# A change to a kernel

A Trainium2 kernel in raw Bass. Each change is traced through the code before it is run; then its result is given, and at the end why.

## The inputs

From the reference program:

~~~python
kernel_name = 'mk_adj_resnorm_d4_adj_256_a24c0c'
~~~

The reference program's inputs, by name, type and shape:

~~~text
x: float32 [4096, 256]
adj: int32 [4096, 4096]
L0_gnn_W: float32 [4, 256, 64]
L0_gnn_a: float32 [4, 128, 1]
L1_gnn_W: float32 [256, 256]
L1_gnn_a1: float32 [64]
L1_gnn_a2: float32 [64]
L2_gnn_W: float32 [256, 256]
L2_gnn_a_src: float32 [256, 1]
L2_gnn_a_dst: float32 [256, 1]
L2_gnn_W_bcdt: float32 [256, 384]
L2_gnn_b_bcdt: float32 [384]
L2_gnn_abp_w: float32 [128, 256]
L2_gnn_abp_b: float32 [256]
L2_gnn_cp_w: float32 [128, 1]
L2_gnn_cp_b: float32 [1]
L2_gnn_W_hz: float32 [256, 1024]
L2_gnn_b_hz: float32 [1024]
L2_gnn_out_w: float32 [512, 256]
L2_gnn_out_b: float32 [256]
L2_gnn_fe1_w: float32 [256, 512]
L2_gnn_fe1_b: float32 [512]
L2_gnn_fe_ln_g: float32 [512]
L2_gnn_fe_ln_b: float32 [512]
L2_gnn_fe2_w: float32 [512, 256]
L2_gnn_fe2_b: float32 [256]
L2_gnn_A: float32 [128]
L2_gnn_D: float32 [1]
L2_gnn_g1_w: float32 [512, 512]
L2_gnn_g1_b: float32 [512]
L2_gnn_g_ln_g: float32 [512]
L2_gnn_g_ln_b: float32 [512]
L2_gnn_g2_w: float32 [512, 256]
L2_gnn_g2_b: float32 [256]
L2_gnn_ln_g: float32 [256]
L2_gnn_ln_b: float32 [256]
L3_gnn_W: float32 [256, 256]
L3_gnn_b: float32 [256]
L3_gnn_a: float32 [256, 1]
~~~

## The kernel

This version passes the check below. Parts that the changes do not touch are left out, as marked.

~~~python
from contextlib import ExitStack
import concourse.bass as bass
from concourse import mybir
ds = bass.ds
ALU = mybir.AluOpType
ACT = mybir.ActivationFunctionType
AX = mybir.AxisListType
RMAX = bass.bass_isa.ReduceOp.max
F32 = mybir.dt.float32
BF16 = mybir.dt.bfloat16
FP8 = mybir.dt.float8e4
U8 = mybir.dt.uint8
U32 = mybir.dt.uint32
I32 = mybir.dt.int32
P = 128
N = 4096
F = 256
T = N // P
QT = 4
QUADS = T // QT
H = 4
# ... lines 22 to 24 left out
KW = PARTS * C
GT = 4
GI = GT * P
NG = N // GI
BITS = 8
Q = T // BITS
WORDS = GI // 4
ONE = 0x40404040
BIG = 2.0 ** 60
SLOPES = (0.01, 0.2, 0.2)
EPS = 1e-5
CHUNK = 8
# ... lines 37 to 43 stand in the diff
EI = ET * P
EG = T // ET
# ... lines 46 to 51 stand in the diff
def first_values_before(l):
    return sum(2 * FIRST_CHUNKS for m in TURN if m < l)
B2 = 1.0 - SLOPES[2]
# ... lines 55 to 68 left out
class Chain:
    def __init__(self, sem):
        self.sem, self.start, self.local, self.base = sem, 0, 0, 0
    def enter(self, i, per):
        self.base, self.per, self.local = self.start + i * per, per, 0
    def settle(self):
        self.start += self.local
        self.base, self.local = self.start, 0
    def leave(self, trips):
        assert self.local == self.per, (self.local, self.per)
        self.start += trips * self.per
        self.base, self.local = self.start, 0
    def next(self):
        self.local += 1
        return self.base + self.local
def gnn_kernel(nc, A, out, last_layer=3):
    with ExitStack() as ctx:
        def sb(name, shape, dt=F32):
            return ctx.enter_context(nc.sbuf_tensor(name, shape, dt))
        def sem(name):
            return ctx.enter_context(nc.semaphore(name))
        packed = sb("packed", [P, Q, N // 4], U32)
# ... lines 91 to 93 left out
        values = sb("values", [P, 2, T, 2 * KW], BF16)
# ... lines 95 to 101 left out
        arena = sb("arena", [P, T * F])
        weights = sb("weights", [P, 2, F + 2 * H])
        avec = sb("avec", [P, 2, F])
        bvec = sb("bvec", [P, F])
        scores = sb("scores", [P, 2 * H, T])
        kscores = sb("kscores", [P, H, T])
        kpass = sb("kpass", [P, 2, T])
        emul = sb("emul", [P, 2, H, T])
        cmul = sb("cmul", [P, 2, H, T])
        zrow = sb("zrow", [P, 3, H, T])
        smax = sb("smax", [P, 2, H])
        srcT = sb("srcT", [P, P])
# ... lines 114 to 120 stand in the diff
        minus_half, minus_one = exponents[:, 0:1], exponents[:, 1:1 + GT].unsqueeze(2)
        credits = sb("credits", [P, 16])
# ... lines 123 to 129 stand in the diff
        xT = tiles_room[:, 0:QT * F]
        vtmp_dve = tiles_room[:, QT * F:QT * F + CHUNK * 2 * C].rearrange("p (a n c) -> p a n c", a=2, c=C)
        ex = [vroom[:, i * QT * F:(i + 1) * QT * F].rearrange("p (t f) -> p t f", t=QT) for i in range(3)]
# ... lines 133 to 197 left out
        bank = [ctx.enter_context(nc.psum_tensor(f"bank{i}", [P, 512], F32)) for i in range(8)]
        ps_a, ps_b, ps_c, ps_d = (bank[i][:, :] for i in (5, 6, 7, 4))
        ps_o1 = [(ps_b, ps_c), (bank[0][:, :], bank[1][:, :])]
        ps_o3 = [(ps_a, ps_c), (bank[0][:, :], bank[1][:, :])]
        ps_o4 = [ps_a, bank[0][:, :]]
        ps_3T, ps_3h = [bank[2][:, :], bank[3][:, :]], [ps_d, ps_b]
        src_dram = [nc.dram_tensor(f"src_dram{l}", [H * T, P], F32)[:, :] for l in range(3)]
# ... lines 205 to 214 stand in the diff
        s_elulow = sem("elu_low")
        s_eluadd = sem("elu_added")
        s_eluexp = sem("elu_exp")
# ... lines 218 to 223 left out
        s_h = sem("h_made")
# ... lines 225 to 227 left out
        s_src = sem("src_transposed")
# ... lines 229 to 236 left out
        s_vals = sem("values_made")
        s_srow = [sem("srow_loaded0"), sem("srow_loaded1")]
        s_above = sem("above_made")
        s_sides = sem("sides_made")
        s_unit = sem("unit_multiplied")
        s_sums = sem("sums_made")
        s_quot = sem("quotients_made")
        s_out = sem("out_stored")
        s_kpass = sem("pass_scores_made")
        class E:
            pass
        E.weights, E.rows, E.last_row = sem("e_weights_loaded"), sem("e_rows_loaded"), sem("e_ln_b_loaded")
# ... lines 249 to 251 left out
        E.slice, E.bank, E.raw = sem("e_slice_multiplied"), sem("e_bank_done"), sem("e_bank_copied")
# ... lines 253 to 268 left out
        SUMS = NG * H + 1
        @block.sync
        def _(sp):
            def load_vector(dst, src):
                sp.dma_start(dst, src.partition_broadcast(P)).then_inc(s_w, 16)
            def load_weights(l):
                if l == 0:
                    for k in range(2):
                        sp.dma_start(weights[:, k, 0:F].rearrange("p (h d) -> p h d", h=H),
                                     A["L0_gnn_W"][:, k * P:(k + 1) * P, :].rearrange("h p d -> p h d"))\
                            .then_inc(s_w, 16)
                    for s in range(2):
                        for hd in range(H):
                            load_vector(avec[:, s, hd * D:(hd + 1) * D], A["L0_gnn_a"][hd, s * D:(s + 1) * D, 0])
                    return
                sp.dma_start(weights[:, :, 0:F], A[f"L{l}_gnn_W"].rearrange("(k p) f -> p k f", p=P))\
                    .then_inc(s_w, 16)
                if l == 1:
                    for s, name in enumerate(("L1_gnn_a1", "L1_gnn_a2")):
                        for hd in range(H):
                            load_vector(avec[:, s, hd * D:(hd + 1) * D], A[name])
                elif l == 2:
                    load_vector(avec[:, 0, :], A["L2_gnn_a_src"][:, 0])
                    load_vector(avec[:, 1, :], A["L2_gnn_a_dst"][:, 0])
                else:
# ... lines 294 to 300 stand in the diff
                sp.wait_ge(s_src, l + 1)
                sp.dma_start(src_dram[l], srcT[:, :]).then_inc(s_srcst, 16)
                sp.wait_ge(s_srcst, 16 * (l + 1))
                flat = src_dram[l].rearrange("a b -> (a b)")
                def load(slot, grp):
                    sp.dma_start(srow[:, slot, :], flat[ds(grp * GI, GI)].partition_broadcast(P))\
                        .then_inc(s_srow[slot], 16)
                def load_next(gg, slot):
                    sp.wait_ge(s_above, (gg * 2 + (l * H * NG + slot - 1)) * BITS)
                    load(slot, gg * 2 + slot)
                if l == 2:
                    load(0, 0)
                    load(1, 1)
                    for g in range(2, NG):
# ... lines 315 to 330 stand in the diff
            def e_matrices():
                sp.wait_ge(s_packed, T + CREDIT)
                bcdt = A["L2_gnn_W_bcdt"].rearrange("(k p) f -> p k f", p=P)
                sp.dma_start(m_bdtc[:, :, 0:SD], bcdt[:, :, 0:SD]).then_inc(E.weights, 16)
                sp.dma_start(m_bdtc[:, :, SD:2 * SD], bcdt[:, :, 2 * SD:3 * SD]).then_inc(E.weights, 16)
                for name, m in (("fe1_w", m_fe1), ("W_hz", m_hz), ("fe2_w", m_fe2), ("out_w", m_out),
                                ("g1_w", m_g1)):
                    sp.dma_start(m, A[f"L2_gnn_{name}"].rearrange("(k p) f -> p k f", p=P)).then_inc(E.weights, 16)
                sp.dma_start(m_abp, A["L2_gnn_abp_w"]).then_inc(E.weights, 16)
            def e_rows():
                sp.wait_ge(s_unit, (H + H - 1) * UNITS + CREDIT)
                sp.dma_start(m_g2, A["L2_gnn_g2_w"].rearrange("(k p) f -> p k f", p=P)).then_inc(E.weights, 16)
                sp.dma_start(w_c, A["L2_gnn_W_bcdt"].rearrange("(k p) f -> p k f", p=P)[:, :, SD:2 * SD])\
                    .then_inc(E.rows, 16)
                for dst, src in ((row_A, A["L2_gnn_A"]), (row_cp, A["L2_gnn_cp_w"][:, 0]),
# ... lines 346 to 351 left out
                    sp.dma_start(dst, src.partition_broadcast(P)).then_inc(E.rows, 16)
                for name, c in (("abp_b", c_abp), ("b_hz", c_hz), ("fe_ln_g", ln_full[:, 0:4]),
                                ("fe_ln_b", ln_full[:, 4:8]), ("g_ln_g", ln_full[:, 8:12]),
                                ("g_ln_b", ln_full[:, 12:16])):
                    sp.dma_start(c, A[f"L2_gnn_{name}"].rearrange("(c p) -> p c", p=P),
# ... lines 357 to 375 stand in the diff
                    sp.wait_ge(s_exps, 3)
                    sp.dma_start(row["ln_b"], A["L2_gnn_ln_b"].partition_broadcast(P)).then_inc(E.last_row, 16)
                    score_rows(2)
                    sp.wait_ge(E.uT, 4 * EG)
# ... lines 380 to 382 left out
            with sp.Fori(0, QUADS) as q:
                sp.wait_ge(s_xmade, q * QT + (T * NORMS[4] + QT))
                sp.dma_start(out[ds(q * (QT * P), QT * P), :].rearrange("(t p) f -> p t f", p=P),
                             x[:, ds(q * QT, QT), :]).then_inc(s_out, 16)
            sp.wait_ge(s_out, 16 * QUADS)
        loaded_weights = [16 * 10, 16 * 19, 16 * 22, 16 * 25]
        E_WEIGHTS, E_ROWS = 16 * 9, 16 * 20
        def value_parts(eng, chain, vtmp, l, kind, j0, n, p, slot):
            big, rest = vtmp[:, 0, 0:n, :], vtmp[:, 1, 0:n, :]
            factor, hd = (emul[:, kind, p:p + 1], p) if l < 3 else (emul[:, 0, 1:2], 2 * p + kind)
            e = factor[:, :, ds(j0, n)].rearrange("p a n -> p n a")
            part = [values[:, slot, ds(j0, n), kind * KW + i * C:kind * KW + (i + 1) * C] for i in range(PARTS)]
            eng.tensor_copy(big[:, :, D:C], e)
            eng.tensor_tensor(big[:, :, 0:D], h[:, ds(j0, n), hd * D:(hd + 1) * D],
                              e.to_broadcast([P, n, D]), ALU.mult).then_inc(chain.sem, 1)
            eng.wait_ge(chain.sem, chain.next())
            eng.nop(nofuse=True)
            eng.tensor_copy(part[0], big).then_inc(chain.sem, 1)
            eng.wait_ge(chain.sem, chain.next())
            eng.nop(nofuse=True)
            eng.tensor_tensor(rest, big, part[0], ALU.subtract).then_inc(chain.sem, 1)
            eng.wait_ge(chain.sem, chain.next())
            eng.nop(nofuse=True)
            eng.tensor_copy(part[1], rest).then_inc(chain.sem, 1)
            eng.wait_ge(chain.sem, chain.next())
            eng.nop(nofuse=True)
            return eng.tensor_tensor(part[2], rest, part[1], ALU.subtract)
# ... lines 410 to 419 left out
        def _(pool):
            chain = Chain(s_pool)
            pool.memset(exponents[:, 1:1 + GT], -1.0)
            for i, signal in enumerate((s_quot, s_quot)):
                pool.memset(credits[:, 12 + i:13 + i], 0.0).then_inc(signal, 1)
# ... lines 425 to 435 left out
            def make_rstd(l, q, st=lnst):
                pool.wait_ge(s_var, q + (NORMS[l] * QUADS + 1))
                pool.nop(nofuse=True)
                pool.tensor_scalar(st[:, :, 8:9], st[:, :, 7:8], EPS, None, ALU.add).then_inc(s_pool, 1)
                pool.wait_ge(s_pool, chain.next())
                pool.tensor_tensor(st[:, :, 9:10], st[:, :, 8:9],
# ... lines 442 to 456 stand in the diff
                if l < 3:
                    c = [cmul[:, s, p:p + 1, ds(g * GT, GT)].rearrange("p a n -> p n a")
                         .to_broadcast([P, GT, C]) for s in range(2)]
                    pool.tensor_tensor(quot[:, 0], sums[:, par, :, 0, :], c[0], ALU.mult)
                    pool.tensor_tensor(quot[:, 1], sums[:, par, :, 1, :], c[1], ALU.mult)\
                        .then_inc(s_pool, 1)
                    pool.wait_ge(s_pool, chain.next())
                    pool.nop(nofuse=True)
                    pool.tensor_tensor(quot[:, 2], quot[:, 0], quot[:, 1], ALU.add).then_inc(s_pool, 1)
                    pool.wait_ge(s_pool, chain.next())
                    pool.nop(nofuse=True)
                    total, inverse = quot[:, 2], quot[:, 0, :, 0:1]
                    pool.tensor_tensor(inverse, total[:, :, D:C], minus_one, ALU.pow)\
                        .then_inc(s_pool, 1)
                    pool.wait_ge(s_pool, chain.next())
                    pool.nop(nofuse=True)
                    done = pool.tensor_tensor(dst, total[:, :, 0:D], inverse.to_broadcast([P, GT, D]), ALU.mult)
                    done.then_inc(s_quot, 1)
                    return
                total = sums[:, par]
                least, inverse = (quot[:, i, :, 0:2].unsqueeze(3) for i in range(2))
                pool.tensor_scalar(least, total[:, :, :, D:C], 2e-38, None, ALU.max).then_inc(s_pool, 1)
                pool.wait_ge(s_pool, chain.next())
                pool.nop(nofuse=True)
                pool.tensor_tensor(quot[:, 1, :, 0:2], quot[:, 0, :, 0:2], minus_one.to_broadcast([P, GT, 2]), ALU.pow)\
                    .then_inc(s_pool, 1)
                pool.wait_ge(s_pool, chain.next())
# ... lines 484 to 507 stand in the diff
                        for par in range(2):
                            g = gg * 2 + par
# ... lines 510 to 538 left out
            def dense2():
# ... lines 540 to 554 left out
                def parts(j):
# ... lines 556 to 558 left out
                    at, b = (j % 2) * ET, j // (EG - 1)
# ... lines 560 to 614 left out
        def _(act):
            def copy_quad_xT(l, q):
                for half in range(2):
                    act.wait_ge(s_xtps, q * 2 + (l * 2 * QUADS + half + 2))
                    act.activation(xT[:, 2 * half:2 * half + 2].rearrange("p t k n -> p (t k n)"), bank[half][:, :],
                                   ACT.Copy).then_inc(s_xt, 1)
# ... lines 621 to 632 left out
            def stats(l):
                if l < 3:
                    act.wait_ge(s_srcps, l + 1)
                    act.activation(srcT[:, :], bank[4][:, 0:P], ACT.Copy).then_inc(s_src, 1)
# ... lines 637 to 647 left out
            def first_cast(l, u, i):
                for kind, (vtmp, _, _, part) in enumerate(first_tiles(l, u)):
# ... lines 650 to 659 stand in the diff
                        last = act.activation(above[:, k % 2, q, :], srow[:, par, :], ACT.Relu, scale=BIG,
                                              bias=kpass[:, p % 2, k * Q + q:k * Q + q + 1], saturate=False)
# ... lines 662 to 668 stand in the diff
                    for k in range(BITS):
                        above_of(k, range(Q))
                    return
                for k in range(0, BITS, 2):
# ... lines 673 to 684 left out
                        above_of(k + 1, (2, 3))
                    else:
# ... lines 687 to 700 stand in the diff
                for u in range(BITS // 2):
                    for i in range(2):
# ... lines 703 to 861 left out
            for l in range(last_layer + 1):
                if l == 3:
                    dense2()
                if l == 1:
                    for q in range(3):
# ... lines 867 to 875 stand in the diff
                    attention(l)
                elif l == 3:
# ... lines 878 to 884 left out
        def _(pe):
            def dense(l, q):
                for half in range(2):
                    for i in (2 * half, 2 * half + 1):
                        if l > 0:
                            pe.wait_ge(s_xmade, q * QT + (NORMS[l] * T + i + 1))
# ... lines 891 to 894 left out
                pe.wait_ge(s_h, q * QT + (l * T + 1))
                width = F + 2 * H
                for i in range(QT):
                    pe.wait_ge(s_xt, q * 2 + (l * 2 * QUADS + i // 2 + 1))
                    for k in range(2):
# ... lines 900 to 923 stand in the diff
                    pe.wait_ge(s_sides, at * BITS + (TURN[l] * H * UNITS + k + 1 + CREDIT))
                    pe.nop(nofuse=True)
                    for q in range(Q):
                        v = values[:, slot, k * Q + q, :]
                        start, final = (k == 0 and q == 0), (k == BITS - 1 and q == Q - 1)
                        for it in range(GT):
                            acc = bank[GT * par + it]
                            rows = slice(it * P, (it + 1) * P)
                            if l < 3:
                                pe.matmul(acc[:, 0:KW], pos[:, k % 2, q, :].bitcast(FP8)[:, rows], v[:, 0:KW],
                                          start=start, stop=final, skip_group_check=True)
                                last = pe.matmul(acc[:, KW:2 * KW], neg[:, k % 2, q, :].bitcast(FP8)[:, rows],
                                                 v[:, KW:2 * KW], start=False, stop=final, skip_group_check=True)
                            else:
# ... lines 938 to 967 stand in the diff
                def product(dst, lhsT, rhs):
                    for k in range(len(lhsT)):
                        last = pe.matmul(dst, lhsT[k], rhs[k], start=(k == 0), stop=(k == len(lhsT) - 1))
                    return last
                def rows(m, t):
# ... lines 973 to 975 left out
                def across(ps, tiles, made):
# ... lines 977 to 980 left out
                    last.then_inc(made, 1)
# ... lines 982 to 1011 left out
                def comb(j):
                    at, b = (j % 2) * ET, j // (EG - 1)
# ... lines 1014 to 1160 left out
            for i, signal in enumerate((s_unit, s_unit, s_packmm, s_packmm, s_xtps)):
                pe.transpose(bank[i][:, 0:P], ident[:, :], ident[:, :]).then_inc(signal, 1)
            for l in range(last_layer + 1):
                if l == 3:
                    dense2()
                if l < 3:
                    pe.wait_ge(s_wfix, l + 1)
# ... lines 1168 to 1174 stand in the diff
                    attention(l)
            if last_layer == 2:
                dense2()
# ... lines 1178 to 1213 stand in the diff
                if l == 1:
                    dve.wait_ge(s_eluexp, q + 1)
                    dve.scalar_tensor_tensor(out=ex[q % 3], in0=ex[q % 3], scalar=-1.0, in1=hq, op0=ALU.add,
                                             op1=ALU.max).then_inc(s_dve, 1)
                    dve.wait_ge(s_dve, chain.next())
                    dve.tensor_tensor(xq, xq, ex[q % 3], ALU.add).then_inc(s_eluadd, 1)
                    dve.wait_ge(s_eluadd, q + 1)
                else:
                    dve.tensor_tensor(xq, xq, hq, ALU.add).then_inc(s_dve, 1)
# ... lines 1223 to 1322 left out
            def stats(l):
# ... lines 1324 to 1342 left out
                dve.tensor_tensor(z, src, top, ALU.add).then_inc(s_dve, 1)
                dve.wait_ge(s_dve, chain.next())
                dve.tensor_scalar(az, z, SLOPES[l], None, ALU.mult).then_inc(s_dve, 1)
# ... lines 1346 to 1350 left out
                dve.tensor_scalar(kscores[:, :, :], dst, BIG, None, ALU.mult).then_inc(s_shift, 1)
                chain.settle()
                dve.wait_ge(s_exps, l + 1)
            def sum_parts(l, half, slot, it):
                parts = bank[GT * half + it][:, 0:2 * KW].rearrange("p (k a c) -> p k c a", k=2, a=PARTS)
# ... lines 1356 to 1362 stand in the diff
                    last = sum_parts(l, half, slot, it)
                last.then_inc(s_sums, 1)
            LINKS = {0: 2 * BITS, 1: 2 * BITS, 3: 0}
            def output_norm(q, k):
                xq, hq = (m[:, ds(q * QT, QT), :] for m in (x, h))
                if k == 2:
                    dve.wait_ge(s_quot, q + (2 * H * NG + (PASSES[3] - 1) * NG + 1 + CREDIT))
                    dve.tensor_tensor(xq, xq, hq, ALU.add).then_inc(s_dve, 1)
# ... lines 1371 to 1382 left out
                elif k in (6, 7):
                    dve.wait_ge(s_rstd, q + (NORMS[4] * QUADS + 1))
                    for i in (0, 1) if k == 6 else (2, 3):
# ... lines 1386 to 1392 stand in the diff
                    chain.enter(norm, 2)
                for k in range(BITS):
# ... lines 1395 to 1401 stand in the diff
                        first_products(l, k // 2)
                    if l == 3:
                        dve.wait_ge(s_unit, unit - 1 + CREDIT)
                        dve.tensor_scalar(edge[:, r], words, shift[0], ONE, shift[1], ALU.bitwise_and)\
                            .then_inc(s_sides, 1)
# ... lines 1407 to 1410 left out
                    else:
# ... lines 1412 to 1416 left out
                        dve.wait_ge(s_above, unit + 1)
                        dve.wait_ge(s_unit, unit - 1 + CREDIT)
                        dve.tensor_tensor(pos[:, r], edge[:, r], above[:, r].bitcast(U32), ALU.bitwise_and)\
                            .then_inc(s_dve, 1)
                        if first and k % 2 == 0:
# ... lines 1422 to 1440 stand in the diff
                with dve.Fori(first, NG // 2) as gg:
                    for par in range(2):
# ... lines 1443 to 1467 stand in the diff
                        one_pass(l, p)
                    chain.leave(H * NG)
# ... lines 1470 to 1482 left out
            def dense2():
# ... lines 1484 to 1494 left out
                def norm(n, rstd_made, tile, st, signal):
# ... lines 1496 to 1526 left out
                def hs2_of(i):
# ... lines 1528 to 1530 left out
                    made = hs2[:, i % 2]
# ... lines 1532 to 1565 left out
                def tanh_scores(r):
# ... lines 1567 to 1570 left out
                    made = dve.tensor_reduce(scores3[:, 0, r * ET:(r + 1) * ET], low3[r % 2], AX.X, ALU.add)
# ... lines 1572 to 1649 left out
                fused_norm(EG - 3)
                g_in(EG - 2, 0)
# ... lines 1652 to 1658 stand in the diff
                g_in(EG - 1, 0)
                tanh_scores(0)
# ... lines 1661 to 1696 left out
            for i, signal in enumerate((s_sides, s_sides, s_h, s_packed, s_packed)):
                dve.memset(credits[:, 3 + i:4 + i], 0.0).then_inc(signal, 1)
            for it in range(GT):
                dve.memset(bank[it][:, :], 0.0)
                last = dve.memset(bank[GT + it][:, :], 0.0)
            last.then_inc(s_const, 1)
            dve.memset(credits[:, 2:3], 0.0).then_inc(s_sums, 1)
# ... lines 1704 to 1715 stand in the diff
                    stats2()
                else:
                    stats(l)
# ... lines 1719 to 1723 left out
def kernel(**inputs):
# ... lines 1725 to 1730 left out
    for name, a in inputs.items():
        a = _np.ascontiguousarray(a)
        arrays[f"in_{name}_dram"] = a
        args[name] = nc.dram_tensor(f"in_{name}_dram", a.shape, _mybir.dt.from_np(a.dtype),
                                    kind="ExternalInput").ap()
# ... lines 1736 to 1739 left out
~~~

## The check

Each version is built for the chip and then run in the instruction-level simulator with its race detector on. The run must end, and the outputs must be finite and agree with the reference within bounds. A version can fail by a data race, a semaphore race, a deadlock, NaN or inf, wrong values, a read of memory that it has not written, or a refusal by the build. The simulator fills memory that was never written with NaN and refuses most reads of bytes that still belong to an earlier tile.

## Change 1, to the kernel above

~~~diff
--- before.py
+++ after.py
@@ -37,7 +37,6 @@
 FIRST_CHUNKS = T // CHUNK
 UNITS = NG * BITS
 PACKED_FIRST = QUADS
-PACKING = (T - PACKED_FIRST) // GT
 DI = 512
 SD = 128
 ET = 2
@@ -46,6 +45,14 @@
 CREDIT = 2
 NORMS = {1: 0, 2: 1, 4: 2}
 TURN = {0: 0, 1: 1, 3: 2}
+FRONT = [(0, 0), (0, 1), (0, 2), (0, 3), (0, 4), (1, 0), (0, 5), (0, 6), (0, 7), (1, 1)]
+PACKS = 3
+PACKING = (T - PACKED_FIRST) // PACKS
+def packs_of(at):
+    return range(PACKED_FIRST + at * PACKS, PACKED_FIRST + (at + 1) * PACKS) if at < PACKING else ()
+def packed_before(at):
+    return PACKED_FIRST + min(at, PACKING) * PACKS
+assert all(packed_before(at) >= (g + 1) * GT for at, (p, g) in enumerate(FRONT)) and packed_before(PACKING) == T
 PASSES = {0: H, 1: H, 3: H // 2}
 def values_before(l):
     return sum((H - 1) * NG for m in TURN if m < l)
@@ -114,7 +121,7 @@
         sums = sb("sums", [P, 2, GT, 2, C])
         quot = sb("quot", [P, 3, GT, C])
         vtmp_pool = sb("vtmp_pool", [P, 2, CHUNK, C])
-        prod = vtmp_pool[:, 0].rearrange("p n c -> p (n c)")[:, 0:2 * F].rearrange("p (s f) -> p s f", s=2)
+        prod = zrow[:, :, :, :].rearrange("p a h t -> p (a h t)")[:, 0:F]
         lnst2 = sb("lnst", [P, 2, QT, 16])
         lnst = lnst2[:, 0]
         exponents = sb("exponents", [P, 1 + GT])
@@ -123,7 +130,7 @@
         ident = sb("ident", [P, P])
         powers = sb("powers", [P, BITS, P], BF16)
         adj_in = arena[:, 0:4096].bitcast(I32).rearrange("p (s n) -> p s n", s=2)
-        adj_bf = arena[:, 4096:6144].bitcast(BF16).rearrange("p (s n) -> p s n", s=2)
+        adj_bf = arena[:, 4096:8192].bitcast(BF16).rearrange("p (t s n) -> p t s n", t=2, s=2)
         packed_bytes = packed[:, :, :].bitcast(U8)
         vroom = values[:, :, :, :].rearrange("p s t c -> p (s t c)").bitcast(F32)
         tiles_room = vroom[:, T * KW:]
@@ -205,10 +212,12 @@
         s_x = sem("x_loaded")
         s_w = sem("weights_loaded")
         s_wfix = sem("weights_fixed")
+        s_fold = sem("weights_times_a")
         s_adj = [sem("adj_loaded0"), sem("adj_loaded1")]
         s_adjbf = sem("adj_is_bf16")
         s_packmm = sem("pack_matmul")
         s_packed = sem("packed_stored")
+        s_banksum = sem("bank_summed")
         s_const = sem("constants_made")
         s_dve = sem("dve_chain")
         s_pool = sem("pool_chain")
@@ -294,7 +303,8 @@
                     load_vector(bvec[:, :], A["L3_gnn_b"])
             def load_adj(t):
                 for half in range(2):
-                    sp.wait_ge(s_adjbf, t * 2 + (half - 1))
+                    if t > 0:
+                        sp.wait_ge(s_adjbf, t * 2 + (half - 1))
                     sp.dma_start(adj_in[:, half, :], A["adj"][ds(t * P, P), half * 2048:(half + 1) * 2048])\
                         .then_inc(s_adj[half], 16)
             def score_rows(l):
@@ -315,16 +325,19 @@
                         sp.wait_ge(E.relu, (g - 1) * (BITS * Q))
                         load(g % 2, g)
                     return
-                first = 0
+                load(0, 0)
+                load(1, NG * FRONT[1][0] + FRONT[1][1] if l == 0 else 1)
+                first = 1
                 if l == 0:
-                    load(0, 0)
-                    load(1, 1)
-                    with sp.Fori(0, PACKING // 2) as gg:
-                        for slot in range(2):
-                            for i in range(GT):
-                                load_adj(gg * (2 * GT) + (PACKED_FIRST + slot * GT + i))
-                            load_next(gg + 1, slot)
-                    first = 1 + PACKING // 2
+                    for at in range(1, len(FRONT) - 1):
+                        for t in packs_of(at - 1):
+                            if t > PACKED_FIRST:
+                                load_adj(t)
+                        p, g = FRONT[at + 1]
+                        sp.wait_ge(s_above, at * BITS)
+                        load((at + 1) % 2, p * NG + g)
+                    first = len(FRONT) // 2
+                load_weights(l + 1)
                 with sp.Fori(first, H * NG // 2) as gg:
                     for slot in range(2):
                         load_next(gg, slot)
@@ -357,19 +370,16 @@
                                  allow_slow_non_contiguous=True).then_inc(E.rows, 16)
             sp.dma_start(x[:, :, :], A["x"].rearrange("(t p) f -> p t f", p=P)).then_inc(s_x, 16)
             load_weights(0)
-            for half in range(2):
-                sp.dma_start(adj_in[:, half, :], A["adj"][0:P, half * 2048:(half + 1) * 2048])\
-                    .then_inc(s_adj[half], 16)
-            with sp.Fori(1, PACKED_FIRST) as t:
+            for t in range(PACKED_FIRST + 1):
                 load_adj(t)
             for l in range(4):
                 if l == 1:
                     e_matrices()
                 if l < 2:
                     score_rows(l)
-                if l < min(3, last_layer):
-                    sp.wait_ge(s_h, T * (l + 1) + 1)
-                    load_weights(l + 1)
+                if l == 2:
+                    sp.wait_ge(s_h, T * 3 + 1)
+                    load_weights(3)
                 if l == 1:
                     e_rows()
                 if l == 2:
@@ -442,15 +452,15 @@
                                    minus_half.unsqueeze(2).to_broadcast([P, QT, 1]), ALU.pow)\
                     .then_inc(s_rstd, 1)
             def rstd_of_quads(l):
-                for q in range(QUADS):
+                for q in range(1, QUADS):
                     make_rstd(l, q, lnst2[:, q % 2])
                 chain.settle()
             def global_max(l):
                 n = H if l < 2 else 1
                 pool.wait_ge(s_pmax, l + 1)
                 pool.partition_all_reduce(smax[:, 1, 0:n], smax[:, 0, 0:n], P, RMAX).then_inc(s_max, 1)
-            def quotient(l, p, g, par):
-                pool.wait_ge(s_sums, p * NG + g + (TURN[l] * SUMS + 3))
+            def quotient(l, p, g, par, at=None):
+                pool.wait_ge(s_sums, (p * NG + g if at is None else at) + (TURN[l] * SUMS + 3))
                 pool.nop(nofuse=True)
                 width = F // PASSES[l]
                 dst = h[:, ds(g * GT, GT), p * width:(p + 1) * width]
@@ -484,24 +494,46 @@
                 pool.nop(nofuse=True)
                 pool.tensor_tensor(dst.rearrange("p t (k d) -> p t k d", k=2), total[:, :, :, 0:D],
                                    inverse.to_broadcast([P, GT, 2, D]), ALU.mult).then_inc(s_quot, 1)
+            def values_of(l, p, g):
+                for kind in range(2):
+                    made = value_parts(pool, chain, vtmp_pool, l, kind, g * GT, GT, p, p % 2)
+                made.then_inc(s_vals, 1)
+            def front():
+                values = {0: (0, 1, 2), 1: (3, 4, 5), 2: (6, 7)}
+                for at, (p, g) in enumerate(FRONT[:-1]):
+                    for v in values.get(at, ()):
+                        values_of(0, 1, v)
+                    quotient(0, p, g, at % 2, at)
+                pool.wait_ge(s_unit, (NG + 1) * BITS + CREDIT)
+                for g in range(2):
+                    values_of(0, 2, g)
+                for g in range(1, NG):
+                    if g > 1:
+                        values_of(0, 2, g)
+                    quotient(0, 1, g, g % 2)
+                chain.settle()
             def attention(l):
                 links = 3 if l < 3 else 2
                 per_group = VALUE_LINKS * 2 + links
                 pool.wait_ge(s_vfirst, first_values_before(l) + 2 * FIRST_CHUNKS)
-                for p in range(PASSES[l] - (l == 3)):
+                if l == 0:
+                    front()
+                for p in range(2 if l == 0 else 0, PASSES[l] - (l == 3)):
                     if p == PASSES[l] - 1:
-                        with pool.Fori(0, NG // 2) as gg:
+                        with pool.Fori(0, NG // 2 - 1) as gg:
                             for par in range(2):
                                 g = gg * 2 + par
                                 chain.enter(g, links)
                                 quotient(l, p, g, par)
-                        chain.leave(NG)
+                        chain.leave(NG - 2)
+                        quotient(l, p, NG - 2, 0)
+                        make_rstd(l + 1, 0, lnst2[:, 0])
+                        quotient(l, p, NG - 1, 1)
+                        chain.settle()
                         continue
                     pool.wait_ge(s_unit, p * UNITS + (CREDIT + TURN[l] * H * UNITS))
                     def next_values(g):
-                        for kind in range(2):
-                            made = value_parts(pool, chain, vtmp_pool, l, kind, g * GT, GT, p + 1, 1 - p % 2)
-                        made.then_inc(s_vals, 1)
+                        values_of(l, p + 1, g)
                     next_values(0)
                     chain.settle()
                     with pool.Fori(0, NG // 2 - 1) as gg:
@@ -650,10 +682,14 @@
                     act.wait_ge((s_vbig, s_vrest)[i], first_values_before(l) + 2 * u + kind + 1)
                     act.activation(part[i], vtmp[:, i], ACT.Copy).then_inc(s_vcast, 1)
                     yield
-            def group(l, p, gg, par, first=False):
+            def group(l, p, gg, par, first=False, at=None):
+                if at is None:
+                    sides, rows = gg * (2 * BITS) + (p * UNITS + par * BITS), gg * 16 + p * (NG // 2) * 16
+                else:
+                    sides, rows = at * BITS, at // 2 * 16
                 def above_of(k, qs):
                     if qs[0] == 0:
-                        act.wait_ge(s_sides, gg * (2 * BITS) + ((l * H + p) * UNITS + par * BITS + k - 1 + CREDIT))
+                        act.wait_ge(s_sides, sides + (l * H * UNITS + k - 1 + CREDIT))
                         if not first:
                             act.nop(nofuse=True)
                     for q in qs:
@@ -662,7 +698,7 @@
                     if qs[-1] == Q - 1:
                         last.then_inc(s_above, 1)
                 def row_there():
-                    act.wait_ge(s_srow[par], gg * 16 + (p * (NG // 2) + l * H * NG // 2 + 1) * 16)
+                    act.wait_ge(s_srow[par], rows + (l * H * NG // 2 + 1) * 16)
                 if not first:
                     row_there()
                     act.nop(nofuse=True)
@@ -687,14 +723,25 @@
                         row_there()
                         above_of(k, range(Q))
                         above_of(k + 1, range(Q))
+            def scores_of(l, p):
+                act.activation(kpass[:, p % 2, :], kscores[:, p, :], ACT.Copy).then_inc(s_kpass, 1)
+                act.wait_ge(s_kpass, p + (l * H + 1))
             def attention(l):
-                for p in range(H):
-                    act.activation(kpass[:, p % 2, :], kscores[:, p, :], ACT.Copy).then_inc(s_kpass, 1)
-                    act.wait_ge(s_kpass, p + (l * H + 1))
-                    if p == 0:
+                scores_of(l, 0)
+                if l == 0:
+                    scores_of(0, 1)
+                    for at, (p, g) in enumerate(FRONT):
+                        group(0, p, None, at % 2, first=(at == 0), at=at)
+                else:
+                    for par in range(2):
+                        group(l, 0, 0, par, first=(par == 0))
+                    with act.Fori(1, NG // 2) as gg:
                         for par in range(2):
-                            group(l, 0, 0, par, first=(par == 0))
-                    with act.Fori(1 if p == 0 else 0, NG // 2) as gg:
+                            group(l, 0, gg, par)
+                for p in range(1, H):
+                    if l > 0 or p > 1:
+                        scores_of(l, p)
+                    with act.Fori(1 if l == 0 and p == 1 else 0, NG // 2) as gg:
                         for par in range(2):
                             group(l, p, gg, par)
             def first_casts3():
@@ -867,9 +914,9 @@
                         elu_exp(q)
                 if l < 3:
                     for q in range(QUADS):
+                        copy_quad_xT(l, q)
                         if l == 1 and q + 3 < QUADS:
                             elu_exp(q + 3)
-                        copy_quad_xT(l, q)
                         copy_quad_h(l, q)
                 stats(l)
                 if l < 2:
@@ -900,24 +947,24 @@
                         last = pe.matmul(bank[2 + i][:, 0:width], xT[:, i, k, :], weights[:, k, 0:width],
                                          start=(k == 0), stop=(k == 1))
                     last.then_inc(s_hps, 1)
-            def pack(t, par):
+            def pack_half(t, half, b):
+                pe.wait_ge(s_adjbf, t * 2 + half + 1)
+                for k in range(half * (BITS // 2), (half + 1) * (BITS // 2)):
+                    for q in range(Q):
+                        j = k * Q + q - half * (T // 2)
+                        last = pe.matmul(bank[b][:, q * P:(q + 1) * P], adj_bf[:, t % 2, half, j * P:(j + 1) * P],
+                                         powers[:, k, :], start=(k == 0 and q == 0),
+                                         stop=(k == BITS - 1 and q == Q - 1), skip_group_check=True)
+                last.then_inc(s_packmm, 1)
+            def pack(t):
                 pe.wait_ge(s_packed, t + 1)
                 for half in range(2):
-                    pe.wait_ge(s_adjbf, t * 2 + half + 1)
-                    pe.nop(nofuse=True)
-                    for k in range(half * (BITS // 2), (half + 1) * (BITS // 2)):
-                        for q in range(Q):
-                            j = k * Q + q - half * (T // 2)
-                            last = pe.matmul(bank[6 + par][:, q * P:(q + 1) * P],
-                                             adj_bf[:, half, j * P:(j + 1) * P], powers[:, k, :],
-                                             start=(k == 0 and q == 0), stop=(k == BITS - 1 and q == Q - 1),
-                                             skip_group_check=True)
-                    last.then_inc(s_packmm, 1)
+                    pack_half(t, half, 6 + t % 2)
             def src_rows(l):
                 pe.wait_ge(s_h, T * (l + 1) + 1)
                 pe.transpose(bank[4][:, 0:P], scores[:, 0:H, :].rearrange("p h t -> p (h t)"), ident[:, :])\
                     .then_inc(s_srcps, 1)
-            def group(l, slot, par, at, packing=None, first=False):
+            def group(l, slot, par, at, packs=(), first=False):
                 for k in range(BITS):
                     if first and k % 2 == 0:
                         pe.wait_ge(s_vfirst, first_values_before(l) + k + 2)
@@ -938,30 +985,37 @@
                                 last = pe.matmul(acc[:, 0:2 * KW], edge[:, k % 2, q, :].bitcast(FP8)[:, rows], v,
                                                  start=start, stop=final)
                     last.then_inc(s_unit, 1)
-                    if packing is not None and k % 2 == 0:
-                        pack(packing + k // 2, k // 2 % 2)
+                    if 1 <= k <= 2 * len(packs):
+                        n, half = divmod(k - 1, 2)
+                        if half == 0:
+                            if at == 0:
+                                pe.wait_ge(s_src, 1)
+                                pe.wait_ge(s_packed, PACKED_FIRST + CREDIT)
+                            else:
+                                pe.wait_ge(s_banksum, PACKS * (at - 1) + n + 1)
+                        pack_half(packs[n], half, GT * (1 - par) + n)
             def one_pass(l, p):
+                begun = p == 0 or (l == 0 and p == 1)
                 if p > 0:
                     pe.wait_ge(s_vals, p * NG + values_before(l))
-                else:
+                if p == 0:
                     for par in range(2):
                         pe.wait_ge(s_sums, TURN[l] * SUMS + par + 1)
                         group(l, 0, par, par, first=(par == 0))
-                with pe.Fori(1 if p == 0 else 0, NG // 2) as gg:
+                with pe.Fori(1 if begun else 0, NG // 2) as gg:
                     for par in range(2):
                         pe.wait_ge(s_sums, gg * 2 + (p * NG + TURN[l] * SUMS + par + 1))
                         pe.nop(nofuse=True)
                         group(l, p % 2, par, gg * 2 + (p * NG + par))
             def attention(l):
                 if l == 0:
-                    pe.wait_ge(s_sums, 2)
-                    group(0, 0, 0, 0, PACKED_FIRST, first=True)
-                    for begin, end in ((1, PACKING), (PACKING, NG)):
-                        with pe.Fori(begin, end) as g:
-                            pe.wait_ge(s_sums, g + 2)
-                            pe.nop(nofuse=True)
-                            group(0, 0, 0, g, g * GT + PACKED_FIRST if end == PACKING else None)
-                    pe.wait_ge(s_sums, NG + 2)
+                    for at, (p, g) in enumerate(FRONT):
+                        if (p, g) == (1, 0):
+                            pe.wait_ge(s_vals, NG)
+                        pe.wait_ge(s_sums, at + 1)
+                        if at > 0:
+                            pe.wait_ge(s_packed, packed_before(at) + CREDIT)
+                        group(0, p, at % 2, at, packs_of(at), first=(at == 0))
                 for p in range(l == 0, PASSES[l]):
                     one_pass(l, p)
             def dense2():
@@ -1168,7 +1222,7 @@
                     for q in range(QUADS):
                         dense(l, q)
                         if l == 0:
-                            pack(q, q % 2)
+                            pack(q)
                 if l < 3:
                     src_rows(l)
                 if l != 2:
@@ -1178,36 +1232,30 @@
         @block.vector
         def _(dve):
             chain = Chain(s_dve)
-            def fold_weights(l):
+            def fold_weights(l, n):
+                k, side = divmod(n, 2)
+                col = F + side * H
                 dve.wait_ge(s_w, loaded_weights[l])
-                for k in range(2):
-                    for s in range(2):
-                        if l < 3:
-                            product = prod[:, s, :]
-                            dve.tensor_tensor(product, weights[:, k, 0:F], avec[:, s, :], ALU.mult).then_inc(s_dve, 1)
-                            dve.wait_ge(s_dve, chain.next())
-                            col = F + s * H
-                            if l < 2:
-                                dve.tensor_reduce(weights[:, k, col:col + H],
-                                                  product.rearrange("p (h d) -> p h d", h=H), AX.X, ALU.add)\
-                                    .then_inc(s_dve, 1)
-                                dve.wait_ge(s_dve, chain.next())
-                            else:
-                                dve.tensor_reduce(weights[:, k, col:col + 1], product,
-                                                  AX.X, ALU.add).then_inc(s_dve, 1)
-                                dve.wait_ge(s_dve, chain.next())
-                chain.settle()
-                dve.memset(credits[:, 8 + l:9 + l], 0.0).then_inc(s_wfix, 1)
-            def convert(t):
-                for half in range(2):
-                    dve.wait_ge(s_adj[half], (t + 1) * 16)
-                    dve.wait_ge(s_packmm, t * 2 + (half + 1))
-                    dve.tensor_scalar(adj_bf[:, half, :], adj_in[:, half, :], 0, None, ALU.is_gt)\
-                        .then_inc(s_adjbf, 1)
-            def store_packed(t, par):
+                if n > 0:
+                    dve.wait_ge(s_fold, 7 * l + 2 * n)
+                dve.tensor_tensor(prod, weights[:, k, 0:F], avec[:, side, :], ALU.mult).then_inc(s_fold, 1)
+                dve.wait_ge(s_fold, 7 * l + 2 * n + 1)
+                if l < 2:
+                    last = dve.tensor_reduce(weights[:, k, col:col + H], prod.rearrange("p (h d) -> p h d", h=H),
+                                             AX.X, ALU.add)
+                else:
+                    last = dve.tensor_reduce(weights[:, k, col:col + 1], prod, AX.X, ALU.add)
+                last.then_inc(s_fold if n < 3 else s_wfix, 1)
+            def convert(t, half):
+                dve.wait_ge(s_adj[half], (t + 1) * 16)
+                if t >= 2:
+                    dve.wait_ge(s_packmm, t * 2 + half - 3 + CREDIT)
+                dve.tensor_scalar(adj_bf[:, t % 2, half, :], adj_in[:, half, :], 0, None, ALU.is_gt)\
+                    .then_inc(s_adjbf, 1)
+            def store_packed(t, b):
                 dve.wait_ge(s_packmm, t * 2 + (2 + CREDIT))
-                dve.tensor_copy(packed_bytes[:, :, ds(t * P, P)],
-                                bank[6 + par][:, :].rearrange("p (q n) -> p q n", q=Q)).then_inc(s_packed, 1)
+                dve.tensor_copy(packed_bytes[:, :, t * P:(t + 1) * P],
+                                bank[b][:, :].rearrange("p (q n) -> p q n", q=Q)).then_inc(s_packed, 1)
             def add_to_x(l, q):
                 xq, hq = (m[:, q * QT:(q + 1) * QT, :] for m in (x, h))
                 dve.wait_ge(s_quot, l * H * NG - NG + CREDIT + q + 1)
@@ -1356,7 +1404,7 @@
                 return dve.tensor_reduce(sums[:, slot, it, :, :], parts, AX.X, ALU.add)
             def banks_ready(l, count):
                 dve.wait_ge(s_unit, count * BITS + (TURN[l] * H * UNITS + CREDIT))
-                dve.wait_ge(s_quot, count + (TURN[l] * H * NG + CREDIT - 1))
+                dve.wait_ge(s_quot, count + (TURN[l] * H * NG + CREDIT - 2))
             def evacuate(l, half, slot, count):
                 banks_ready(l, count)
                 for it in range(GT):
@@ -1386,7 +1434,7 @@
                         xt = x[:, ds(q * QT + i, 1), :]
                         dve.tensor_scalar(xt, xt, lnst[:, i, 6:7], lnst[:, i, 9:10], ALU.subtract, ALU.mult)\
                             .then_inc(s_xmade, 1)
-            def group(l, g, gg, par, banks_before, packing=None, norm=None, at_once=False, first=False):
+            def group(l, g, gg, par, banks_before, norm=None, first=False, front=None, fold=None):
                 if norm is None:
                     chain.enter(g, LINKS[l])
                 else:
@@ -1395,7 +1443,10 @@
                     unit = g * BITS + (TURN[l] * H * UNITS + k)
                     r = k % 2
                     shift = (6 - k, ALU.logical_shift_left) if k <= 6 else (1, ALU.logical_shift_right)
-                    words = packed[:, :, ds(gg * (2 * WORDS) + par * WORDS, WORDS)]
+                    if front is None:
+                        words = packed[:, :, ds(gg * (2 * WORDS) + par * WORDS, WORDS)]
+                    else:
+                        words = packed[:, :, front * WORDS:(front + 1) * WORDS]
                     if first and k == 0:
                         dve.memset(credits[:, 2:3], 0.0).then_inc(s_sums, 1)
                     if first and k % 2 == 0:
@@ -1422,19 +1473,23 @@
                             first_lasts(l, k // 2)
                         dve.wait_ge(s_dve, chain.next())
                         dve.tensor_tensor(neg[:, r], edge[:, r], pos[:, r], ALU.bitwise_xor).then_inc(s_sides, 1)
-                    if at_once:
-                        if k == 0 and banks_before is not None:
-                            evacuate(l, banks_before, 1 - par, g)
-                    elif 1 <= k <= GT and banks_before is not None:
+                    if 1 <= k <= GT and banks_before is not None:
                         if k == 1:
                             banks_ready(l, g)
                         summed = sum_parts(l, banks_before, 1 - par, k - 1)
                         if k == GT:
                             summed.then_inc(s_sums, 1)
-                    if packing is not None and k % 2 == 0:
-                        convert(packing + k // 2)
-                    if packing is not None and k % 2 == 1:
-                        store_packed(packing + k // 2, k // 2 % 2)
+                        elif front is not None and packs_of(g):
+                            summed.then_inc(s_banksum, 1)
+                    if front is not None and packs_of(g):
+                        if k < 2 * PACKS:
+                            convert(packs_of(g)[k // 2], k % 2)
+                        if k in (4, 6):
+                            store_packed(packs_of(g)[k // 2 - 2], GT * (1 - par) + k // 2 - 2)
+                    if front is not None and g > 0 and packs_of(g - 1) and k == 0:
+                        store_packed(packs_of(g - 1)[PACKS - 1], GT * par + PACKS - 1)
+                    if fold is not None and k >= GT:
+                        fold_weights(fold, k - GT)
                     if norm is not None:
                         output_norm(norm, k)
             def one_pass(l, p, first=0):
@@ -1443,25 +1498,16 @@
                         group(l, p * NG + gg * 2 + par, gg, par, 1 - par)
             def attention(l):
                 if l == 0:
-                    for par in range(2):
-                        group(0, par, 0, par, 0 if par else None, PACKED_FIRST + par * GT, at_once=True,
-                              first=(par == 0))
-                    for begin, end in ((1, PACKING // 2), (PACKING // 2, NG // 2)):
-                        with dve.Fori(begin, end) as gg:
-                            for par in range(2):
-                                group(0, gg * 2 + par, gg, par, 0,
-                                      gg * (2 * GT) + (PACKED_FIRST + par * GT) if begin == 1 else None,
-                                      at_once=True)
-                    evacuate(0, 0, 1, NG)
-                    group(0, NG, 0, 0, None)
-                    group(0, NG + 1, 0, 1, 0)
+                    for at, (p, g) in enumerate(FRONT):
+                        group(0, at, None, at % 2, 1 - at % 2 if at else None, first=(at == 0), front=g,
+                              fold=1 if at == len(FRONT) - 1 else None)
                     one_pass(0, 1, 1)
                     with dve.Fori(2, H) as p:
                         one_pass(0, p)
                     chain.leave(H * NG)
                     return
                 group(l, 0, 0, 0, None, first=True)
-                group(l, 1, 0, 1, 0)
+                group(l, 1, 0, 1, 0, fold=2 if l == 1 else None)
                 one_pass(l, 0, 1)
                 if l < 3:
                     with dve.Fori(1, H) as p:
@@ -1652,7 +1698,8 @@
                 x_stats(EG - 3)
                 g_in(EG - 2, 1)
                 g_norm(EG - 2, 0)
-                fold_weights(3)
+                dve.wait_ge(s_w, loaded_weights[3])
+                dve.memset(credits[:, 11:12], 0.0).then_inc(s_wfix, 1)
                 x_norm(EG - 3)
                 g_norm(EG - 2, 1)
                 tanh_in(0)
@@ -1704,12 +1751,15 @@
             for l in range(last_layer + 1):
                 if l == 3:
                     dense2()
-                else:
-                    fold_weights(l)
                 if l == 0:
-                    for t in range(QUADS):
-                        convert(t)
-                        store_packed(t, t % 2)
+                    for n in range(4):
+                        fold_weights(0, n)
+                    for t in range(PACKED_FIRST + 1):
+                        if t < PACKED_FIRST:
+                            for half in range(2):
+                                convert(t, half)
+                        if t > 0:
+                            store_packed(t - 1, 6 + (t - 1) % 2)
                 elif l < 3:
                     between(l)
                 if l == 2:
~~~

### Trace

1. The diff, hunk by hunk.
- Constants: FRONT (ten groups), PACKS=3, PACKING=8, `packs_of`, `packed_before`.
- `prod` moves to `zrow`; `adj_bf` doubles to arena 4096:8192, indexed by t%2.
- New semaphores `s_fold`, `s_banksum`.
- SP: `load_adj` guard, row loads in FRONT order, earlier `load_weights(l + 1)`.
- Pool: `rstd_of_quads` from 1, `quotient(at)`, `values_of`, `front`, and one `make_rstd` before the last quotient.
- ACT: `group(at)`, `scores_of`, and `copy_quad_xT` before `elu_exp`.
- PE: `pack_half` in banks `GT * (1 - par) + n`, alternating accumulation banks, new waits.
- DVE: `fold_weights` in four pieces, `convert`, `store_packed`, `banks_ready` with CREDIT-2, FRONT groups, and `s_banksum` increments.

2. Constants. T=32, NG=8, GT=4, BITS=8, PACKED_FIRST=8. `packs_of(0)` = 8,9,10; `packs_of(3)` = 17,18,19; `packs_of(7)` = 29,30,31. `packed_before(4)` = 20 against (4+1)*4 = 20, and `packed_before(8)` = 32 against 32. The assert holds, with equality at these two places.

3. Is `prod` safe in `zrow`? It takes 256 of 384 floats. In the printed code `zrow` serves the score statistics, which end before `dve.wait_ge(s_exps, l + 1)`. Each layer's fold raises `s_fold` 4+3=7 times, which matches `7 * l + 2 * n`. Closed. Other users of arena 6144:8192 are left out, so nothing is concluded there.

4. SP loads. `load_adj(9)` waits for `s_adjbf` 17 and 18, from convert(8,0) and (8,1) at DVE at=0, k=0 and 1. At at=8 it loads 29,30,31, waits `s_above` 64 and loads slot 1 for (1,1). The Fori begins at 5: slot 0 waits 72 and loads row 10. ACT's sixth slot-0 load is waited as 16+64+16 = 96, which agrees. Layer 1's unguarded `load(0, 0)` follows `s_src` 2, which depends through x and the quotients on every earlier `s_above`. Closed.

5. Weights. Layer 1's load follows `s_above` 64, past layer 0's dense work and folds. Fold 1 waits for 304. In layer 1, fold 2 sits in group 1, while `load_weights(2)` follows two row loads and does not need group 1. No cycle.

6. Pool. `s_vals` reaches 8 before quotient 2, and PE asks for 8 at at=5. Slot 0 is refilled after `s_unit` 74, when groups 0 to 8 are complete, including (0,7). Quotient indices 9 to 15 match p*NG+g. In DVE group 12, `s_quot` 12 means quotients 0 to 9, and quotient 9 needs the sums made in group 10. For the two `sums` slots, group j needs quotient j-3 done, so count j with two credits is right.

7. Early rstd. Quad 0 needs quotient index 24 through `s_quot` 27, while the pool has already finished index 30. The inner order of `between` is left out, but the printed waits show no need of quotient 31 for quad 0. Chain: `leave(NG - 2)`, then plain `next` calls, then `settle`; the totals follow the increments.

8. PE banks. At at=1, accumulation uses banks 4 to 7 and packing uses 0 to 2. `s_banksum` n+1 comes from DVE's sum of bank n at k=n+1. At at=0 packing uses 4,5,6 after `s_src` 1 and `s_packed` 10. The third pack's bank is reused by the next group, and PE waits `packed_before(at) + CREDIT` first. Closed for PE. `adj_bf` reuse: tile t waits 2t+half-1, which counts pack (t-2, half) plus two credits. Closed.

9. DVE reads of `packed`. When is the third pack stored? Within group at, `if k in (4, 6)` stores packs 0 and 1 only. The third is stored by the following group's `store_packed(packs_of(g - 1)[PACKS - 1], GT * par + PACKS - 1)` at k==0, and that line stands after the sides of k==0 are made. Tiles stored before group at's first read of `words` are therefore 8+3at-1, not `packed_before(at)`.
- at=1: 10, needed 8. at=2: 13, needed 12. at=3: 16, needed 16.
- at=4: 19, needed 20.
- at=6: 25, needed 24. at=7: 28, needed 28. at=8: 31, needed 32.

10. Follow at=4. `words = packed[:, :, front * WORDS:(front + 1) * WORDS]` is words 512:640, bytes 2048:2560, tiles 16 to 19. Tile 19 is `packs_of(3)[2]`. The line making `edge` for l<3 is left out, but `pos` is made from `edge[:, r]` before the store line, so `edge` for k=0 cannot be formed after it. Bit 0 of tile 19 is taken from bytes that nothing has written. They are U32 bits masked with ONE, so the fill gives finite but false edges.

11. The next unit, k=1. After k=0's sides, DVE issues `store_packed(19, ...)`, which increments `s_packed`, then `convert(20, 0)`, then the k=1 edge read over the same bytes. Does DVE wait for that store? There is no DVE wait on `s_packed` in the printed lines. The k=1 wait `s_unit >= unit - 1 + CREDIT` with unit=33 is 34, meaning units 0 to 31. Unit 32 is the first that PE starts after `s_packed` 22, so this wait does not cover the store, and it also stands after the edge. `convert(20, 0)` waits for `s_adj` and for `s_packmm` 39, pack (18,0), neither of which follows the store. The `s_dve` waits of k=0 precede it.

12. Does queue order cover this read after write? The Trainium skill's VectorE page says the DRAIN does not make a same-engine read-after-write safe; it also reports that one intervening op removed the staleness measured. That is a measurement, not an ordering edge, and this kernel puts a semaphore wait after its dependent DVE writes. By k=2, the `s_dve` waits of k=1 order the store. The same pair recurs at at=8 with tile 31.

13. Weighing. The missing tile 19 at at=4, k=0 is certain on every schedule, because both instructions are on one in-order queue. It shows only as wrong finite adjacency bits unless integer reads of unwritten bytes are refused. The first item a race detector can name is the unordered store of tile 19 against the k=1 edge read. The forecast is failure, most likely reported as a data race on `packed`; wrong values or an unwritten-read report are the alternatives from the same misplaced store.

Verdict before the run: it fails with a data race (chance of passing: 10 in 100).

### Result

The version read memory that it had not written, or went out of bounds.

~~~text
RuntimeError: Attempt to read data for sbuf tensor packed (id: 6) accessed memory that's partially uninitialized
~~~

## Trying a fix

Step 9 found this fault: `packed` is partly uninitialized when group 4 reads `words`, because tile 19 is stored later in k=0. Tile 31 at group 8 is alike. Steps 11 and 12 add the missing wait. The store must precede the read and be waited for on `s_packed`.

~~~diff
--- before.py
+++ after.py
@@ -1448,4 +1448,7 @@
                     else:
                         words = packed[:, :, front * WORDS:(front + 1) * WORDS]
+                    if k == 0 and front is not None and g > 0 and packs_of(g - 1):
+                        store_packed(packs_of(g - 1)[PACKS - 1], GT * par + PACKS - 1)
+                        dve.wait_ge(s_packed, packed_before(g) + CREDIT)
                     if first and k == 0:
                         dve.memset(credits[:, 2:3], 0.0).then_inc(s_sums, 1)
@@ -1487,6 +1490,4 @@
                         if k in (4, 6):
                             store_packed(packs_of(g)[k // 2 - 2], GT * (1 - par) + k // 2 - 2)
-                    if front is not None and g > 0 and packs_of(g - 1) and k == 0:
-                        store_packed(packs_of(g - 1)[PACKS - 1], GT * par + PACKS - 1)
                     if fold is not None and k >= GT:
                         fold_weights(fold, k - GT)
~~~

Group 4 now has 20 tiles and group 8 has 32 before the edge read, and the wait counts them with two credits. The store needs only the previous group's unit 6 and converts, all issued earlier, so no cycle arises. PE already waits for this store before reusing the bank. The remaining risk is a second fault in left-out lines, such as other users of arena 6144:8192 or of `zrow`. A pass is more likely than not. Chance of passing: 69 in 100.

The patched version failed with a data race.

~~~text
RaceCondition: Single-core race (core 0)
WRITE(quot) without proper synchronization with prior op READ(quot) which is Pool instruction #133, but this WRITE is only synchronized with Pool instructions through #132.
Prior Instruction I-654 :  PL TensorTensor out=[dt.float32@hv_set+2056:[[8224, 128], [257, 4], [1, 64]]] in=[dt.float32@quot_set+520:[[780, 128], [65, 4], [1, 64]], dt.float32@quot_set:[[780, 128], [65, 4], [0, 64]]] op=AluOpType.mult  update:S[quotients_made]++1
Current Instruction I-657 :  PL TensorTensor out=[dt.float32@quot_set:[[780, 128], [1, 260]]] in=[dt.float32@sums_set+520:[[1040, 128], [130, 4], [1, 65]], dt.float32@cmul_set+12:[[256, 128], [1, 4], [0, 65]]] op=AluOpType.mult 
~~~

### A second try, on top of the first

The uninitialized read is gone, and a fault that it hid now shows. Both instructions are Pool's: the READ is `quotient(0, 0, 2)`'s last product, raising `s_quot`; the WRITE is `quotient(0, 0, 3)`'s first, into `quot[:, 0]`. In `front()`, `values` has no entry for 3, so no chain wait separates them. What ordered such pairs before was DVE: group j waited through `banks_ready` for quotient j-2 before raising the `s_sums` that quotient j-1 awaits. `CREDIT - 2` leaves only quotient j-3, which is right for the two `sums` slots but not for the single `quot`. The last pass's loops of layers 0 and 1 have the same slip. A repair can order each quotient after its predecessor; a Pool wait on `s_quot` does so everywhere and keeps DVE's added slack.

~~~diff
--- before.py
+++ after.py
@@ -461,4 +461,5 @@
                 pool.partition_all_reduce(smax[:, 1, 0:n], smax[:, 0, 0:n], P, RMAX).then_inc(s_max, 1)
             def quotient(l, p, g, par, at=None):
+                pool.wait_ge(s_quot, (p * NG + g if at is None else at) + (TURN[l] * H * NG + CREDIT))
                 pool.wait_ge(s_sums, (p * NG + g if at is None else at) + (TURN[l] * SUMS + 3))
                 pool.nop(nofuse=True)
~~~

Quotient i now waits for the two credits plus i quotients of its layer, after 32 for each earlier layer that makes quotients. Front indices 0 to 8, then 9 to 15, run in that order, and layer 3 starts at 64. Pool itself raises every counted increment beforehand, so the wait cannot deadlock. The risk is another ordering that the old `banks_ready` count gave silently, or a fault in left-out lines on `arena` or `zrow`. A pass is somewhat more likely than not. Chance of passing: 66 in 100.

The patched version passed the check.

The pass confirms that the two patches together remove both reported faults; the patched version was not run on a chip. They cure them: `packed` is stored and waited for before its read, and each quotient follows its predecessor. DVE now stores the third pack before it makes k=0's sides. The `s_quot` wait is redundant where `values_of` stands between quotients. Restoring `CREDIT - 1` in `banks_ready` was another place to mend.

## Why change 1 failed

The deciding rule for `packed` is the check's ban on reading unwritten memory. Before the change, packing ran ahead of use: group g of the first pass, for g from 0 to 5, packed tiles 8+4g to 11+4g, stored them at its own odd k, and they were first read in group g+2. A chip would be harmed by the late store too (not run): bit 0 of tile 19's adjacency would come from whatever the buffer held.

The second fault falls under the check's race rule: in this kernel a Pool write to bytes that an earlier Pool instruction reads needs a wait or an explicit drain that covers that reader. The message shows it, as it counts Pool as synchronized only through the instruction before the reader. `CREDIT - 1` in `banks_ready` had protected these lines by way of DVE. Harm on a chip is not shown for this one: by the Trainium skill's GPSIMD page each core starts its next instruction after finishing its own share, and both instructions cover the same 128 partitions.

The trace in hindsight. Steps 9 and 10 reached the cause, but the end of step 10 was already false: the read does not go on to give "finite but false edges", it is refused. Step 13 went wrong: it set the read aside with "unless integer reads of unwritten bytes are refused". It assumed without checking that integer data escapes the rule, though the check lists a read of unwritten memory without regard to dtype. Step 10 had already placed that read at k=0, before the store, while the race of step 11 needs the later k=1 read.

Step 11 also has two DVE instructions in the wrong order. In the printed code, group 4 at k=0 issues `convert(20, 0)` first and the store of tile 19 after it, so that conversion does not stand between the store and the k=1 edge read.

The race named in step 11 is not shown by any run. The patched version does not have it, because the `s_packed` wait stands between the store and both reads.

Step 6 tested `CREDIT - 2` only against the two `sums` slots and left out `quot`, which has one copy, so its conclusion that the count is right was false. The run of the first try showed what that missed: in `front()` quotients 2 to 8 follow one another with no values between, and nothing else ordered each one's first write after its predecessor's last read. The version failed for two reasons, and the trace found one of them.

To carry over. When a producer is spread over a pipeline's groups and its last store falls into the next group, count the stores issued before that group's first read, not those issued by its end. If that read comes first in program order and is one that the check refuses, the unwritten read is met before any race between the store and later reads, whatever the dtype. When a wait is loosened by one, test every buffer that it ordered, also those ordered only through another engine.
